# A change to a kernel

A Trainium2 kernel in raw Bass. Each change is traced through the code before it is run; then its result is given, and at the end why.

## The inputs

From the reference program:

~~~python
kernel_name = 'mk_perceiver_d1_seqx_r2_9a9650'
~~~

The reference program's inputs, by name, type and shape:

~~~text
x: float32 [16, 64, 512]
ctx_768: float32 [16, 1601, 384]
L0_xattn_ln1_g: float32 [512]
L0_xattn_ln1_b: float32 [512]
L0_xattn_ln2_g: float32 [384]
L0_xattn_ln2_b: float32 [384]
L0_xattn_Wq: float32 [512, 512]
L0_xattn_bq: float32 [512]
L0_xattn_Wk: float32 [384, 512]
L0_xattn_bk: float32 [512]
L0_xattn_Wv: float32 [384, 512]
L0_xattn_bv: float32 [512]
L0_xattn_Wo: float32 [512, 512]
L0_xattn_bo: float32 [512]
L0_attn_Wq: float32 [512, 512]
L0_attn_bq: float32 [512]
L0_attn_Wk: float32 [512, 512]
L0_attn_bk: float32 [512]
L0_attn_Wv: float32 [512, 512]
L0_attn_bv: float32 [512]
L0_attn_Wo: float32 [512, 512]
L0_attn_bo: float32 [512]
L0_attn_rel_emb: float32 [1023, 32]
L0_ffn_W1: float32 [2048, 512]
L0_ffn_b1: float32 [2048]
L0_ffn_W2: float32 [512, 2048]
L0_ffn_b2: float32 [512]
~~~

## The kernel

This version passes the check below. Parts that the changes do not touch are left out, as marked.

~~~python
from contextlib import ExitStack
import concourse.bass as bass
from concourse import mybir
F32 = mybir.dt.float32
F16 = mybir.dt.float16
ALU = mybir.AluOpType
ACT = mybir.ActivationFunctionType
AX = mybir.AxisListType
P = 128
VEC_KEYS = (("xattn_ln1_g", 512), ("xattn_bq", 512), ("xattn_bk", 512), ("xattn_bv", 512), ("attn_bq", 512), ("attn_bk", 512),
            ("ffn_b1", 2048), ("xattn_ln2_g", 384))
def build_program(nc, A, out):
    NT = A["nat"].shape[0]
    D = A["x"].shape[1]
    DC = A["nat"].shape[5]
    E = D
    L = P // 2
    KD, KC, KE = D // P, DC // P, E // P
    FT = A["nat"].shape[1] * 2
    TAIL = A["nat_tail"].shape[1]
    NJ = FT + 1
    NG = FT // 2
    CW = 512
    NCH = FT * P // CW
    NK = FT * P + TAIL
    KF = A["wf"].shape[0]
# ... lines 27 to 36 left out
    with ctx:
# ... lines 38 to 42 left out
        S = [s_ps[:, 512 * i:512 * (i + 1)] for i in range(4)]
# ... lines 44 to 46 left out
        area = sb("area", [P, AREA // 4])
        def carve(at, shape, dt=F32):
            size = 1
            for n in shape[1:]:
                size *= n
            size *= mybir.dt.size(dt)
            assert at % 4 == 0 and at + size <= AREA, (at, size)
            v = area[0:shape[0], at // 4:(at + size + 3) // 4]
            v = v if dt == F32 else v.bitcast(dt)
            if len(shape) > 2:
                letters = "abcde"[:len(shape) - 1]
                v = v.rearrange(f"p ({' '.join(letters)}) -> p {' '.join(letters)}", **{l: n for l, n in zip(letters[1:], shape[2:])})
            return v, at + (size + 3) // 4 * 4
        at = 0
        ones_f, at = carve(at, [P, P])
        ident_f, at = carve(at, [P, P])
        minus_half, at = carve(at, [P, 16])
        x_sb, at = carve(at, [P, NT, D])
# ... lines 65 to 69 left out
        vec, at = carve(at, [P, NVEC])
        def col(key, c, n=1):
            return vec[:, VEC[key] + c:VEC[key] + c + n]
        small, at = carve(at, [P, 160])
        wqk, at = carve(at, [P, KD, DC + 2])
        xwvo, at = carve(at, [P, KC, D])
        rows3, at = carve(at, [P, 3, D])
        xbias, abo, fb2 = rows3[:, 0, :], rows3[:, 1, :], rows3[:, 2, :]
        abv, at = carve(at, [P, D // 2])
        relT, at = carve(at, [P, REL])
        AW_AT = at
        aw = []
        for _ in range(4):
            v, at = carve(at, [P, KD, D])
            aw.append(v)
        awq, awk, awv, awo = aw
        AW_END = at
        at = AW_AT
        wkT, at = carve(at, [P, KE, DC + 2])
        wqT, at = carve(at, [P, KE, D])
        rows_gb, at = carve(at, [P, 2, DC])
        wvT, at = carve(at, [P, KE, DC])
        wo, at = carve(at, [P, KE, D])
        assert at <= AW_END
        at = AW_END
        y, at = carve(at, [P, D])
        yn, at = carve(at, [P, D])
        zn = yn
        wrow, at = carve(at, [P, D])
        yT, at = carve(at, [P, KD, P])
        q2T, at = carve(at, [P, KD, P])
        k2T, at = carve(at, [P, KD, P])
        v2, at = carve(at, [P, 2, D // 2])
        GS_AT = at
        gs, at = carve(at, [P, H, REL])
        ssb, at = carve(at, [P, H, L])
        psb = ssb
        a_sb, _ = carve(GS_AT, [P, KC, P])
        yTx, _ = carve(GS_AT + 6144, [P, KD, P])
        b1row, _ = carve(GS_AT, [P, D])
        junk, _ = carve(GS_AT + 2048, [P, D])
        xvo_bias, _ = carve(GS_AT + 4096, [P, D])
        RSK_AT = at
        rsk, at = carve(at, [P, H, L])
        const_sum, _ = carve(RSK_AT, [P, DC + 2])
        mean_sum, _ = carve(RSK_AT, [P, D])
        bias_sum, _ = carve(RSK_AT + 4 * D, [P, D])
        ptT, at = carve(at, [P, HP, P])
        ctxT, at = carve(at, [P, KD, P])
        rows16, at = carve(at, [P, 5, H])
        st = []
        for _ in range(2):
            v, at = carve(at, [P, NI, 6])
            st.append(v)
        dm, at = carve(at, [P, NI])
        vs, at = carve(at, [P, NI])
        ve, at = carve(at, [P, NI])
        rs = []
        for _ in range(2):
# ... lines 129 to 131 left out
        for _ in range(2):
# ... lines 133 to 135 left out
        spread, at = carve(at, [P, NJ, P])
        sc, at = carve(at, [P, NK])
        Z_AT = at
        zt, _ = carve(at, [P, NT, 2, KD, P], F16)
        at += (NT - 2) * 4 * KD * P
        kt_first, _ = carve(Z_AT, [P, 2, KC, CW])
        assert 8 * KC * CW <= (NT - 2) * 4 * KD * P
        pT = []
        cnat, _ = carve(at, [P, DC])
        cT, _ = carve(at + 4 * 4 * P, [P, KC, P])
        for _ in range(2):
# ... lines 147 to 150 left out
        nat, at = carve(at, [P, NJ, 2, DC])
        KT_AT = at
        kt = []
        for _ in range(2):
            v, at = carve(at, [P, 2, KC, CW])
            kt.append(v)
        KT_END = at
        kt_tail, at = carve(at, [P, 2, KC, TAIL])
        wf16, at = carve(NAT_AT, [P, KF, 2, CW], F16)
        assert at <= KT_AT
        at = KT_AT
        wraw, wneg, gf, gh, gl = [], [], [], [], []
        for _ in range(4):
            v, at = carve(at, [P, 2, CW])
            wraw.append(v)
        for _ in range(2):
# ... lines 167 to 170 left out
        for _ in range(2):
# ... lines 172 to 174 left out
        at = RB_AT
        for _ in range(3):
# ... lines 177 to 179 left out
            gl.append(v)
        assert at <= Z_AT
        def sm(a, n=1):
            return small[:, a:a + n]
        STATX, MVX, VEX, RSX = 0, 6, 8, 9
        STAT1, MV1, VE1, RS1, STAT2, MV2, VE2, RS2 = 10, 16, 18, 19, 20, 26, 28, 29
        WSCALE, WTHR, WNTHR, BMAX, FS, FINV, BEXP, BMX = 30, 32, 34, 36, 37, 38, 39, 40
        KSC, SV, TV, KB, SSUM, G2D, UC, CC, CQ = 44, 48, 52, 56, 60, 64, 68, 72, 74
# ... lines 188 to 194 stand in the diff
        names += ("key_stats dm_done vs_done d2_done var_ready rs_ready factors_spread rb_ps chunk_scored scores_taken chunk_scaled pair_max "
                  "max_shifted exp_bias_ready exp_done pt_turned pt_taken tile_weighted sums_added reciprocal_ready "
                  "context_scaled context_turned cT_taken").split()
        names += ("xattn_ps xattn_taken ln1_stats ln1_moments ln1_var ln1_rstd y_ready abo_added y_turned yT_taken q_ps q_taken k_ps "
                  "k_taken v_ps v_taken relative_ps relative_taken").split()
        names += ("att_scores_ps clip_done radd_done rowmax_done rowsub_done rowexp_done rowsum_done row_scale_step probs_ready "
                  "probs_turned probs_taken values_ps values_taken att_out_ps att_out_taken ln2_stats ln2_moments ln2_var ln2_rstd "
                  "z_ready fb2_added z_turned z_high_ready z_low_ready").split()
        names += ("wsum_done small_ps b1_ps b1_step b1_max_step small_step wthr_ready neg_done ternary_done hidden_ps gelu_done gelu_high "
                  "gelu_low ffn_step ffn_out_ps out_ready").split()
# ... lines 205 to 235 left out
        def _(sp):
            def load_nat(p, k):
                if p:
                    sp.wait_ge(s["tile_weighted"], NJ * (p - 1) + min(2 * k + 2, NJ))
                if k < NG:
                    sp.dma_start(nat[:, 2 * k:2 * k + 2, :, :], A["nat"][p, k]).then_inc(nat_loaded[k], 16)
                else:
                    sp.dma_start(nat[0:TAIL, FT, :, :], A["nat_tail"][p]).then_inc(nat_loaded[k], 16)
            def load_kt(p, ch):
                if ch == NCH:
                    at_least(sp, s["chunk_scored"], 4 * (p - 1) + PLACE[NCH] + 1)
                    sp.dma_start(kt_tail, A["kt_tail"][p]).then_inc(s["kt_tail_loaded"], 16)
                    return
                if (p, ch) not in SLOT:
                    at_least(sp, s["chunk_scored"], 4 * p)
                    sp.dma_start(kt_first, A["kt"][p, ch]).then_inc(s["kt_first_loaded"], 16)
                    return
                i = SLOT[p, ch]
                if i >= 2:
                    q, c = RING[i - 2]
                    sp.wait_ge(s["chunk_scored"], 4 * q + PLACE[c] + 1)
                sp.dma_start(kt[i % 2], A["kt"][p, ch]).then_inc(kt_loaded[i % 2], 16)
            def load_x(t):
                sp.dma_start(x_sb[:, t, :], A["x"][t * P:(t + 1) * P, :]).then_inc(x_loaded[t % 2], 16)
            def load_wm(i):
                at_least(sp, s["wsum_done"], i - 1)
                sp.dma_start(wm[i % 2], A["wf"][i // 2, :, i % 2, :]).then_inc(wm_loaded[i % 2], 16)
            def load_w(f):
                if f >= 4:
                    sp.wait_ge(s["ternary_done"], 2 * (f - 3))
                sp.dma_start(wraw[f % 4], A["wf"][f]).then_inc(wraw_loaded[f % 4], 16)
            sp.dma_start(rows_gb.rearrange("p a b -> p (a b)"), A["rows_gb"].partition_broadcast(P)).then_inc(s["rows_loaded"], 16)
            for e in range(KE):
                sp.dma_start(wkT[:, e, 0:DC], A["wkT"][:, e, :]).then_inc(wk_loaded[e], 16)
                if e == 0:
# ... lines 271 to 276 stand in the diff
            load_kt(0, 1)
            load_nat(0, 1)
            load_kt(0, NCH)
            load_kt(0, 2)
            for k in range(2, 4):
                load_nat(0, k)
            sp.dma_start(wvT, A["wvT"]).then_inc(s["wvo_loaded"], 16)
# ... lines 284 to 290 stand in the diff
            load_kt(1, 0)
            load_kt(1, 1)
            load_kt(1, NCH)
            load_kt(1, 2)
            sp.dma_start(rows3.rearrange("p a b -> p (a b)"), A["rows3"].partition_broadcast(P)).then_inc(s["bias_loaded"], 16)
            sp.dma_start(relT, A["relT"]).then_inc(s["rel_loaded"], 16)
            for o in range(2):
                sp.dma_start(abv[o * L:(o + 1) * L, :], A["abv"][o].partition_broadcast(L)).then_inc(s["abv_loaded"], 16)
            def step(n):
                wms, following = magnitudes(n), magnitudes(n + 1)
                more = n + 1 < NT
                for k in range(NG + 1):
                    if more:
                        load_nat(n + 1, k)
                    if k in (1, 3, NG) and (1, 3, NG).index(k) + 2 < len(wms):
# ... lines 306 to 312 stand in the diff
                if more and n:
                    load_kt(n + 1, 2)
                if len(wms) > 5:
                    load_wm(wms[5])
                if n + 2 < NT:
                    load_kt(n + 2, 0)
                    if n == 0:
                        load_kt(n + 2, 1)
                    load_kt(n + 2, NCH)
                    if n:
# ... lines 323 to 328 stand in the diff
            for f in range(KF):
                load_w(f)
            for t in range(NT):
                sp.wait_ge(s["out_ready"], t + 1)
                sp.dma_start(out[t * P:(t + 1) * P, :], x_sb[:, t, :]).then_inc(s["stored"], 16)
            sp.wait_ge(s["stored"], 16 * NT)
        @block.gpsimd
        def _(pool):
# ... lines 337 to 339 left out
            pool.affine_select(out=ident_f, in_=ones_f, compare_op=ALU.is_equal, fill=0.0, base=0, pattern=[[-1, P]],
                               channel_multiplier=1).then_inc(s["ident_ready"], 1)
            def x_norm(t):
                pool.wait_ge(s["xs_var"], t + 1)
                pool.tensor_tensor(sm(RSX), sm(VEX), minus_half[:, 0:1], ALU.pow).then_inc(s["xs_rstd"], 1)
                pool.wait_ge(s["xs_rstd"], t + 1)
                at_least(pool, s["cq_sum"], t)
                pool.tensor_scalar(y, x_sb[:, t, :], sm(MVX), sm(RSX), ALU.subtract, ALU.mult).then_inc(s["xs_normed"], 1)
            def key_offsets(t):
                if t == 0:
                    pool.wait_ge(s["wrow_ready"], 1)
                pool.wait_ge(s["x_turned"], t + 1)
                pool.tensor_tensor(y, y, wrow, ALU.mult).then_inc(s["cq_terms"], 1)
            def x_bias(t):
                pool.wait_ge(s["mean_ready"], 1)
                pool.wait_ge(s["xs_normed"], t + 1)
                pool.tensor_tensor(x_sb[:, t, :], x_sb[:, t, :], xbias, ALU.add).then_inc(s["x_biased"], 1)
# ... lines 357 to 364 left out
            def radd(t):
                pool.wait_ge(s["clip_done"], t + 1)
                pool.wait_ge(s["skew_loaded"], 32 * (t + 1))
                pool.tensor_tensor(ssb, ssb, rsk, ALU.add).then_inc(s["radd_done"], 1)
# ... lines 369 to 371 left out
            def add_fb2(r):
                pool.wait_ge(s["z_ready"], r + 1)
                pool.tensor_tensor(x_sb[:, r, :], x_sb[:, r, :], fb2, ALU.add).then_inc(s["fb2_added"], 1)
            def add_abo(p):
                pool.wait_ge(s["y_ready"], p + 1)
                pool.tensor_tensor(x_sb[:, p, :], x_sb[:, p, :], abo, ALU.add).then_inc(s["abo_added"], 1)
            def neg(f):
                if f == 0:
                    pool.wait_ge(s["wthr_ready"], 2)
                pool.wait_ge(wraw_loaded[f % 4], 16 * (f // 4 + 1))
                at_least(pool, s["ternary_done"], 2 * (f - 3))
                for w in range(2):
# ... lines 384 to 401 stand in the diff
                if r is not None:
                    probs_scale(r)
                if more:
                    x_bias(p + 1)
                    if r is not None:
                        row_rstd(r, "ln2_var", "ln2_rstd", VE2, RS2)
# ... lines 408 to 415 stand in the diff
                row_rstd(p, "ln1_var", "ln1_rstd", VE1, RS1)
                if n == 0:
                    rstd(p + 1, 1)
                add_abo(p)
                if t is not None and t < LAST_T - 1:
                    radd(t)
            for n in range(NT):
                step(n)
# ... lines 424 to 435 left out
        def _(act):
            act.wait_ge(s["vec_loaded"], 16)
            act.wait_ge(s["x_turned"], 1)
            act.copy(yTx.rearrange("p a b -> p (a b)"), W[2][:, :]).then_inc(s["yTx_out"], 1)
            for c in range(KD):
                act.wait_ge(s["wqk_ps"], c + 1)
                act.activation(wqk[:, c, :], S[c][:, 0:DC + 2], ACT.Identity, bias=0.0, scale=col("xattn_ln1_g", c)).then_inc(s["wqk_ready"], 1)
            def yTx_out(t):
                act.wait_ge(s["x_turned"], t + 1)
                act.copy(yTx.rearrange("p a b -> p (a b)"), W[2][:, :]).then_inc(s["yTx_out"], 1)
            def a_out(t):
# ... lines 447 to 452 stand in the diff
                act.wait_ge(s["cq_terms"], t + 1)
                at_least(act, s["cq_done"], t)
                act.activation(y, y, ACT.Identity, bias=0.0, scale=1.0, accum_out=sm(CQR)).then_inc(s["cq_sum"], 1)
                act.wait_ge(s["cq_sum"], t + 1)
                act.activation(sm(CQ + t), sm(CQR), ACT.Identity, bias=sm(CC), scale=1.0).then_inc(s["cq_done"], 1)
            def spread_factors(p, g):
                n, m = group(g)
                act.wait_ge(s["rs_ready"], 2 * p + (1 if g < 2 else 2))
# ... lines 461 to 463 left out
            def value_out(m):
                act.wait_ge(s["xvo_ps"], m + 1)
                act.copy(xwvo[:, m, :], S[m]).then_inc(s["xvo_taken"], 1)
            def scores_out(p, ch):
                n = CW if ch < NCH else TAIL
                act.wait_ge(s["chunk_scored"], 4 * p + PLACE[ch] + 1)
# ... lines 470 to 498 left out
            def skew_store(t):
                act.wait_ge(s["relative_taken"], HC * (t + 1))
                act.dma_start(skew, gs.rearrange("p h r -> p (h r)")).then_inc(s["skew_stored"], 16)
            def skew_load(t):
                act.wait_ge(s["skew_stored"], 16 * (t + 1))
                at_least(act, s["radd_done"], t)
                for v in range(2):
                    src = bass.AP(tensor=skew.tensor, offset=v * L * H * REL + L - 1, ap=[[H * REL - 1, L], [REL, H], [1, L]])
                    act.dma_start(rsk[v * L:(v + 1) * L, :, :], src).then_inc(s["skew_loaded"], 16)
# ... lines 508 to 523 left out
                act.wait_ge(wm_loaded[i % 2], 16 * (i // 2 + 1))
                act.activation(wm[i % 2], wm[i % 2], ACT.Abs, bias=0.0, scale=1.0, accum_out=sm(WSUM + i % 2 * KF + i // 2)).then_inc(s["wsum_done"], 1)
            act.wait_ge(s["const_ps"], 1)
            act.copy(sm(UC, KC), W[0][:, 0:KC]).then_inc(s["const_taken"], 1)
            act.copy(sm(CC), W[0][:, KC:KC + 1]).then_inc(s["const_taken"], 1)
            a_out(0)
            act.wait_ge(s["wrow_ps"], 1)
            act.copy(wrow, W[1][:, :]).then_inc(s["wrow_ready"], 1)
            scores_out(0, 0)
# ... lines 533 to 542 stand in the diff
                p, t, r = stages(n)
                wms = magnitudes(n)
                more = p + 1 < NT
                if t is not None:
                    q_out(t)
# ... lines 548 to 553 stand in the diff
                    row_exp(r)
                if t is not None:
                    k_out(t)
                    g_out(t)
                    skew_store(t)
                for i in wms[0:2]:
                    magnitude(i)
                context_scale(p)
                if r is not None:
# ... lines 563 to 577 stand in the diff
                if more:
                    spread_factors(p + 1, 0)
                    spread_factors(p + 1, 1)
                if r is not None and more:
                    z_out(r)
                if more:
                    scores_out(p + 1, ORDER[1])
                    scores_out(p + 1, ORDER[2])
                yT_out(p)
                if more:
# ... lines 588 to 627 left out
        def _(pe):
            pe.wait_ge(s["ident_ready"], 1)
# ... lines 630 to 633 left out
                pe.wait_ge(wq_loaded[e], 16)
                pe.wait_ge(s["k_ready"], e + 1)
                for c in range(KD):
                    ins = pe.matmul(S[c][:, 0:DC + 2], wqT[:, e, c * P:(c + 1) * P], wkT[:, e, :], start=(e == 0), stop=(e == KE - 1))
                    if e == KE - 1:
                        ins.then_inc(s["wqk_ps"], 1)
            def bias_max():
                pe.wait_ge(s["b1_max_step"], 2)
# ... lines 642 to 652 stand in the diff
            def a_rows(t):
                pe.wait_ge(s["yTx_out"], t + 1)
                if t == 0:
                    pe.wait_ge(s["wqk_ready"], KD)
                for m in range(KC):
                    for c in range(KD):
                        ins = pe.matmul(W[2][:, m * P:(m + 1) * P], wqk[:, c, m * P:(m + 1) * P], yTx[:, c, :], start=(c == 0), stop=(c == KD - 1))
                ins.then_inc(s["a_ps"], 1)
            def key_factors(p):
                for g in range(4):
# ... lines 663 to 665 left out
                        at_least(pe, s["xattn_taken"], p)
                        if p == LAST_T:
                            pe.wait_ge(s["small_step"], 6)
                    if g == 1:
                        at_least(pe, s["pt_taken"], 4 * p)
                        at_least(pe, s["v_taken"], p - 1)
                        at_least(pe, s["z_low_ready"], p - 2)
                        if p == 0:
# ... lines 674 to 680 stand in the diff
                        dst = W[g][:, i * P:(i + 1) * P] if g < 3 else S[3][:, 0:TAIL]
                        ins = pe.transpose(dst, spread[0:m, 4 * g + i, :], ident_f[0:m, 0:m])
                    ins.then_inc(s["rb_ps"], 1)
            def scores(p, ch):
                n = CW if ch < NCH else TAIL
                if ch == 0:
                    pe.wait_ge(s["a_ready"], KC * (p + 1))
                    at_least(pe, s["clip_done"], p - 1)
                if p == 0:
                    pe.wait_ge(s["wqk_ready"], KD)
                if p == 1:
                    pe.wait_ge(s["xvo_taken"], min(ch + 1, KC))
                    if ch == NCH:
                        pe.wait_ge(s["centered"], KC)
# ... lines 695 to 698 left out
                elif ch < NCH:
                    pe.wait_ge(s["kt_first_loaded"], 16 * (p + 1))
                    x = kt_first
                else:
                    pe.wait_ge(s["kt_tail_loaded"], 16 * (p + 1))
                    x = kt_tail
                for c in range(KC):
                    for u in range(2):
                        ins = pe.matmul(S[ch][u * L:(u + 1) * L, 0:n], a_sb[:, c, u * L:(u + 1) * L], x[:, u, c, :], start=(c == 0), stop=(c == KC - 1))
                ins.then_inc(s["chunk_scored"], 1)
# ... lines 709 to 715 stand in the diff
                        ins = pe.matmul(U[:, m * P:(m + 1) * P], awq[:, c, m * P:(m + 1) * P], yT[:, c, :], start=(c == 0), stop=(c == KD - 1))
                ins.then_inc(s["q_ps"], 1)
            def k_rows(t):
                if t < LAST_T:
                    pe.wait_ge(s["chunk_scaled"], 4 * (t + 1) + 1)
                else:
                    pe.wait_ge(s["att_out_taken"], t - 1)
                for m in range(KD):
# ... lines 724 to 742 left out
            def relative(t):
# ... lines 744 to 747 left out
                if t == 0:
                    pe.wait_ge(s["rel_loaded"], 16)
# ... lines 750 to 785 left out
            def values(t):
                if t == 0:
                    pe.wait_ge(s["pt_taken"], 4 * (t + 2))
                else:
                    pe.wait_ge(s["values_taken"], 2 * t)
                for v in range(2):
                    for c in range(KD):
                        w = awv[:, c, :].rearrange("p (c o n) -> p o c n", o=2, n=P)
                        for o in range(2):
                            ins = pe.matmul(W[1][o * L:(o + 1) * L, v * (D // 2):(v + 1) * (D // 2)], yT[:, c, v * L:(v + 1) * L], w[:, o, :, :],
                                            start=(c == 0), stop=(c == KD - 1))
# ... lines 797 to 802 stand in the diff
                ins.then_inc(s["att_out_ps"], 1)
            def turn_context(p):
                pe.wait_ge(s["context_scaled"], p + 1)
                for c in range(KC):
                    ins = pe.transpose(U[:, c * P:(c + 1) * P], cnat[:, c * P:(c + 1) * P], ident_f)
                ins.then_inc(s["context_turned"], 1)
            def xattn_o(p):
                pe.wait_ge(s["cT_taken"], p + 1)
                if p < LAST_T:
                    at_least(pe, s["att_out_taken"], p - 1)
                if p == 0:
                    pe.wait_ge(s["centered"], KC)
                    pe.wait_ge(s["vbias_taken"], 1)
# ... lines 816 to 820 left out
                for c in range(KC):
                    ins = pe.matmul(dst[:, :], cT[:, c, :], xwvo[:, c, :], start=(c == 0), stop=(c == KC - 1))
# ... lines 823 to 849 left out
            def y_turn(t):
                pe.wait_ge(s["y_ready"], t + 1)
                pe.wait_ge(s["a_ready"], KC * min(t + 2, NT))
# ... lines 853 to 862 left out
            x_turn(0)
            fold_qk(KE - 1)
            bias_max()
            pe.wait_ge(s["t_ready"], KE + 1)
            for m in range(KC):
                pe.matmul(W[0][:, m:m + 1], const_sum[:, m * P:(m + 1) * P], ones_f[:, 0:1], start=True, stop=True)
            pe.matmul(W[0][:, KC:KC + 1], const_sum[:, DC:DC + 1].to_broadcast([P, P]), ones_f[:, 0:1], start=True, stop=True).then_inc(s["const_ps"], 1)
            a_rows(0)
            for c in range(KD):
                ins = pe.matmul(W[1][:, c * P:(c + 1) * P], wqk[:, c, DC:DC + 1].to_broadcast([P, P]), ident_f, start=True, stop=True)
# ... lines 873 to 878 stand in the diff
                for m in ms:
                    for e in range(KE):
                        ins = pe.matmul(S[m], wvT[:, e, m * P:(m + 1) * P], wo[:, e, :], start=(e == 0), stop=(e == KE - 1))
                    ins.then_inc(s["xvo_ps"], 1)
            def value_mean():
                pe.wait_ge(s["g2d_ready"], KC + 1)
                pe.wait_ge(s["chunk_scaled"], 4)
                pe.matmul(S[3], ones_f, mean_sum, start=True, stop=True).then_inc(s["center_ps"], 1)
            def value_bias():
                pe.wait_ge(s["sv_ready"], KE + 1)
                pe.wait_ge(s["chunk_scaled"], 1)
                pe.matmul(W[0][:, :], ones_f, bias_sum, start=True, stop=True).then_inc(s["vbias_ps"], 1)
            def step(n):
                p, t, r = stages(n)
                more = p + 1 < NT
# ... lines 894 to 903 stand in the diff
                if t is not None:
                    relative(t)
                turn_probs(p, 1)
                weighted(p, 0)
                turn_probs(p, 2)
                weighted(p, 1)
                if n == 0:
                    value_bias()
                turn_probs(p, 3)
                weighted(p, 2)
                weighted(p, 3)
                if r is not None:
                    att_turn(r)
                if t is not None:
                    att_scores(t)
                if n == 0:
                    value_mean()
# ... lines 921 to 933 stand in the diff
                if more:
                    scores(p + 1, ORDER[0])
                    xattn_o(p)
                    if r is not None:
                        z_turn(r)
                if more:
                    scores(p + 1, ORDER[1])
                    scores(p + 1, ORDER[2])
# ... lines 942 to 944 left out
                if more:
# ... lines 946 to 1006 left out
        def _(dve):
# ... lines 1008 to 1020 left out
            def bias_scale():
                INT = mybir.dt.int32
                dve.wait_ge(s["b1_ps"], 2)
                link(dve.tensor_scalar(sm(BEXP), U[:, P:P + 1], float(D), None, ALU.add), 1)
                link(dve.tensor_scalar(sm(BEXP).bitcast(INT), sm(BEXP).bitcast(INT), 0x7F800000, None, ALU.bitwise_and), 2)
                link(dve.tensor_scalar(sm(FS).bitcast(INT), sm(BEXP).bitcast(INT), -1.0, float((127 + 14 + 127) << 23), ALU.mult, ALU.add), 3)
                link(dve.tensor_scalar(sm(FINV).bitcast(INT), sm(BEXP).bitcast(INT), 1.0, float(-(14 << 23)), ALU.mult, ALU.add), 4)
            def small_values():
                dve.wait_ge(s["small_ps"], 1)
                for w in range(2):
                    link(dve.tensor_reduce(sm(WSCALE + w), W[0][:, KF * w:KF * (w + 1)], AX.X, ALU.add), 5 + w)
# ... lines 1032 to 1037 left out
            for e in range(KE):
                at_least(dve, s["k_dot"], e)
                dve.wait_ge(wk_loaded[e], 16)
                dve.tensor_tensor_reduce(jk, wkT[:, e, 0:DC], b2row, 1.0, 0.0, ALU.mult, ALU.add, sm(KB + e)).then_inc(s["k_dot"], 1)
                dve.wait_ge(s["k_dot"], e + 1)
                dve.tensor_scalar(wkT[:, e, DC:DC + 1], sm(KB + e), col("xattn_bk", e), SCALE, ALU.add, ALU.mult).then_inc(s["k_scaled"], 1)
                dve.tensor_tensor_reduce(wkT[:, e, 0:DC], wkT[:, e, 0:DC], g2row, SCALE, 0.0, ALU.mult, ALU.add, sm(SSUM + e)).then_inc(s["k_scaled"], 1)
# ... lines 1045 to 1048 left out
            def x_stats(t):
                dve.wait_ge(x_loaded[t % 2], 16 * (t // 2 + 1))
                dve.bn_stats(sm(STATX, 6), x_sb[:, t, :]).then_inc(s["xs_stats"], 1)
                dve.wait_ge(s["xs_stats"], t + 1)
                at_least(dve, s["xs_normed"], t)
                dve.bn_aggr(sm(MVX, 2), sm(STATX, 6)).then_inc(s["xs_moments"], 1)
                dve.wait_ge(s["xs_moments"], t + 1)
                dve.tensor_scalar(sm(VEX), sm(MVX + 1), 1.0 + EPS, EPS * EPS, ALU.mult, ALU.add).then_inc(s["xs_var"], 1)
            def key_stats(p, k):
                b = p % 2
                if p == 0 and k == 0:
                    dve.wait_ge(s["padding_set"], 2)
                dve.wait_ge(nat_loaded[k], 16 * (p + 1))
                for j in (2 * k, 2 * k + 1):
                    m = P if j < FT else TAIL
                    if j < NJ:
                        for u in range(2):
                            dve.bn_stats(st[b][0:m, 2 * j + u, :], nat[0:m, j, u, :]).then_inc(s["key_stats"], 1)
                if k in (3, NG):
                    half = k // NG
                    sl = slice(0, 16) if half == 0 else slice(16, NI)
                    i = 2 * p + half
                    dve.wait_ge(s["key_stats"], NI * p + sl.stop)
                    at_least(dve, s["rs_ready"], i - 1)
                    dve.tensor_tensor(dm[:, sl], st[b][:, sl, 1], st[b][:, sl, 4], ALU.subtract).then_inc(s["dm_done"], 1)
                    dve.scalar_tensor_tensor(out=vs[:, sl], in0=st[b][:, sl, 2], scalar=DC * EPS, in1=st[b][:, sl, 5], op0=ALU.add,
                                             op1=ALU.add).then_inc(s["vs_done"], 1)
                    dve.wait_ge(s["dm_done"], i + 1)
                    dve.scalar_tensor_tensor(out=dm[:, sl], in0=dm[:, sl], scalar=0.25, in1=dm[:, sl], op0=ALU.mult,
                                             op1=ALU.mult).then_inc(s["d2_done"], 1)
                    dve.wait_ge(s["vs_done"], i + 1)
                    dve.wait_ge(s["d2_done"], i + 1)
                    dve.scalar_tensor_tensor(out=ve[:, sl], in0=vs[:, sl], scalar=1.0 / DC, in1=dm[:, sl], op0=ALU.mult,
                                             op1=ALU.add).then_inc(s["var_ready"], 1)
            bias_max()
            x_stats(0)
# ... lines 1085 to 1087 left out
            for e in range(KE):
                dve.wait_ge(s["k_dot"], KE + e)
                dve.tensor_tensor_reduce(junk, wqT[:, e, :], b1row, 1.0, 0.0, ALU.mult, ALU.add, sm(TV + e)).then_inc(s["k_dot"], 1)
            dve.wait_ge(s["k_dot"], 2 * KE)
            dve.tensor_tensor(sm(TV, KE), sm(TV, KE), col("xattn_bq", 0, KE), ALU.add).then_inc(s["t_ready"], 1)
            dve.wait_ge(s["t_ready"], 1)
            dve.tensor_scalar(const_sum, wkT[:, 0, :], sm(TV), None, ALU.mult).then_inc(s["t_ready"], 1)
            for e in range(1, KE):
                dve.wait_ge(s["t_ready"], e + 1)
                dve.scalar_tensor_tensor(out=const_sum, in0=wkT[:, e, :], scalar=sm(TV + e), in1=const_sum, op0=ALU.mult,
# ... lines 1098 to 1105 stand in the diff
            def scale_scores(p, ch):
                n = CW if ch < NCH else TAIL
                src = W[ch] if ch < NCH else S[3]
                dve.wait_ge(s["rb_ps"], 4 * p + ch + 1)
                dve.wait_ge(s["scores_taken"], 4 * p + PLACE[ch] + 1)
                dve.tensor_tensor_reduce(sc[:, chunk(ch)], src[:, 0:n], sc[:, chunk(ch)], 1.0, -3.0e38, ALU.mult, ALU.max,
                                         sm(MX + ch)).then_inc(s["chunk_scaled"], 1)
            def exp_bias(p):
# ... lines 1114 to 1117 left out
                dve.tensor_scalar(sm(MQ), sm(MONE), sm(CQ + p), None, ALU.add).then_inc(s["max_shifted"], 1)
# ... lines 1119 to 1127 left out
            def reciprocal(p):
                dve.wait_ge(s["exp_done"], 3 * (p + 1))
                dve.tensor_reduce(sm(ZT), sm(ZS, 3), AX.X, ALU.add).then_inc(s["sums_added"], 1)
# ... lines 1131 to 1136 left out
            def row_shift(t):
                if t >= LAST_T - 1:
                    dve.wait_ge(s["clip_done"], t + 1)
                    dve.wait_ge(s["skew_loaded"], 32 * (t + 1))
                    dve.tensor_tensor(ssb, ssb, rsk, ALU.add).then_inc(s["radd_done"], 1)
# ... lines 1142 to 1145 left out
            def row_scale(t):
                dve.wait_ge(s["rowexp_done"], t + 1)
                dve.tensor_reduce(rows16[:, 1, :], psb, AX.X, ALU.add).then_inc(s["rowsum_done"], 1)
# ... lines 1149 to 1153 left out
                dve.tensor_scalar(rows16[:, 3, :], rows16[:, 3, :], 1e-8, None, ALU.add).then_inc(s["row_scale_step"], 1)
# ... lines 1155 to 1161 left out
            def v_out(t):
                dve.wait_ge(s["v_ps"], t + 1)
                if t == 0:
                    dve.wait_ge(s["abv_loaded"], 32)
                at_least(dve, s["values_ps"], t)
                dve.tensor_tensor(v2, W[1][:, :].rearrange("p (v x) -> p v x", v=2), abv.unsqueeze(1).to_broadcast([P, 2, D // 2]),
                                  ALU.add).then_inc(s["v_taken"], 1)
            def row_moments(t, src, stat, mvc, vec_, names):
# ... lines 1170 to 1174 left out
                dve.tensor_scalar(sm(vec_), sm(mvc + 1), EPS, None, ALU.add).then_inc(s[c_], 1)
            def x1_sum(t):
# ... lines 1177 to 1180 left out
                dve.tensor_tensor(x, x, src[:, :], ALU.add).then_inc(s["xattn_taken"], 1)
# ... lines 1182 to 1188 left out
            def x2_sum(t):
# ... lines 1190 to 1193 left out
                dve.tensor_tensor(x, x, src[:, :], ALU.add).then_inc(s["att_out_taken"], 1)
# ... lines 1195 to 1213 left out
            def value_dots():
                dve.wait_ge(s["wvo_loaded"], 32)
                for e in range(KE):
                    dve.wait_ge(s["k_dot"], 2 * KE + e)
                    dve.tensor_tensor_reduce(jk, wvT[:, e, :], b2row, 1.0, 0.0, ALU.mult, ALU.add, sm(SV + e)).then_inc(s["k_dot"], 1)
                dve.wait_ge(s["k_dot"], 3 * KE)
                dve.tensor_tensor(sm(SV, KE), sm(SV, KE), col("xattn_bv", 0, KE), ALU.add).then_inc(s["sv_ready"], 1)
                dve.wait_ge(s["sv_ready"], 1)
                dve.tensor_scalar(bias_sum, wo[:, 0, :], sm(SV), None, ALU.mult).then_inc(s["sv_ready"], 1)
                for e in range(1, KE):
                    dve.wait_ge(s["sv_ready"], e + 1)
                    dve.scalar_tensor_tensor(out=bias_sum, in0=wo[:, e, :], scalar=sm(SV + e), in1=bias_sum, op0=ALU.mult,
                                             op1=ALU.add).then_inc(s["sv_ready"], 1)
            def value_means():
                dve.wait_ge(s["g2d_ready"], 1)
                dve.wait_ge(s["xvo_taken"], 1)
                dve.tensor_scalar(mean_sum, xwvo[:, 0, :], sm(G2D), None, ALU.mult).then_inc(s["g2d_ready"], 1)
                for m in range(1, KC):
                    dve.wait_ge(s["xvo_taken"], m + 1)
                    dve.wait_ge(s["g2d_ready"], m + 1)
                    dve.scalar_tensor_tensor(out=mean_sum, in0=xwvo[:, m, :], scalar=sm(G2D + m), in1=mean_sum, op0=ALU.mult,
                                             op1=ALU.add).then_inc(s["g2d_ready"], 1)
            def value_center():
                dve.wait_ge(s["center_ps"], 1)
                for m in range(KC):
                    dve.scalar_tensor_tensor(out=xwvo[:, m, :], in0=xwvo[:, m, :], scalar=col("xattn_ln2_g", m), in1=S[3], op0=ALU.mult,
                                             op1=ALU.subtract).then_inc(s["centered"], 1)
            def step(n):
                p, t, r = stages(n)
                more = p + 1 < NT
                def stats(k):
                    if more:
                        key_stats(p + 1, k)
# ... lines 1247 to 1264 stand in the diff
                if not more:
                    return
                stats(0)
                if n == 0:
                    value_center()
                stats(1)
                if t is not None:
                    clip(t)
# ... lines 1273 to 1328 left out
            def result(t):
# ... lines 1330 to 1332 left out
                dve.scalar_tensor_tensor(out=x, in0=S[t % 4], scalar=sm(FINV), in1=x, op0=ALU.mult, op1=ALU.add).then_inc(s["out_ready"], 1)
# ... lines 1334 to 1353 left out
def kernel(**inputs):
# ... lines 1355 to 1360 left out
    B, S, DC = ctx.shape
# ... lines 1362 to 1375 left out
    arrays = {
# ... lines 1377 to 1385 left out
        "aw": _np.stack([by_rows(n["L0_attn_" + k]) for k in ("Wq", "Wk", "Wv", "Wo")]),
        "wf": _np.stack([w1, w2], axis=2),
        "vec": _np.concatenate([n["L0_" + k].reshape(-1, P).T for k, _ in VEC_KEYS], axis=1),
# ... lines 1389 to 1403 left out
~~~

## The check

Each version is built for the chip and then run in the instruction-level simulator with its race detector on. The run must end, and the outputs must be finite and agree with the reference within bounds. A version can fail by a data race, a semaphore race, a deadlock, NaN or inf, wrong values, a read of memory that it has not written, or a refusal by the build. The simulator fills memory that was never written with NaN and refuses most reads of bytes that still belong to an earlier tile. The race detector takes semaphore waits and drains, with what follows from them, as order. Queue order serves between TensorE's matmuls and transposes, except in the row-tile case below; on another engine it does not order a compute instruction's write after an earlier compute instruction's read, whatever the distance. It also counts as data races, when nothing orders them, two engines on one PSUM bank and 32-partition quadrant, reads included; two matmuls from different row tiles of one tiling mode into one bank and quadrant; and two Pool instructions in which different Q7 cores both read or both write the same 16 partitions, the cores being counted from each operand's start partition. A wait on an engine's compute instruction covers its earlier compute instructions. Most reads of SBUF or PSUM bytes last written under another tensor's name are refused, padding included.

## Change 1, to the kernel above

~~~diff
--- before.py
+++ after.py
@@ -188,7 +188,7 @@
         MX, MONE, MQ, EB, ZS, ZT, RZ, CQR, WSUM = 84, 88, 89, 90, 91, 95, 96, 97, 100
         skew = nc.dram_tensor("skew", (P, H * REL), F32, kind="Internal").ap()
         names = ("consts_ready ident_ready padding_set rows_loaded b1_loaded vec_loaded wvo_loaded bias_loaded "
-                 "rel_loaded dense_loaded abv_loaded kt_tail_loaded kt_first_loaded skew_stored skew_loaded stored").split()
+                 "rel_loaded dense_loaded awo_loaded abv_loaded kt_tail_loaded kt_first_loaded skew_stored skew_loaded stored").split()
         names += ("k_dot k_scaled k_ready t_ready sv_ready ksc_ready g2d_ready wqk_ps wqk_ready const_ps const_taken wrow_ps "
                   "wrow_ready xvo_ps xvo_taken center_ps centered vbias_ps vbias_taken x_biased mean_ready").split()
         names += "xs_stats xs_moments xs_var xs_rstd xs_normed x_turned yTx_out a_ps a_ready cq_terms cq_sum cq_done".split()
@@ -271,6 +271,7 @@
                     sp.dma_start(vec, A["vec"]).then_inc(s["vec_loaded"], 16)
                 sp.dma_start(wqT[:, e, :], A["wqT"][:, e, :]).then_inc(wq_loaded[e], 16)
             load_x(0)
+            load_x(1)
             sp.dma_start(b1row, A["b1row"].partition_broadcast(P)).then_inc(s["b1_loaded"], 16)
             load_kt(0, 0)
             load_nat(0, 0)
@@ -284,7 +285,6 @@
             sp.dma_start(wo, A["wo"]).then_inc(s["wvo_loaded"], 16)
             for k in range(4, NG + 1):
                 load_nat(0, k)
-            load_x(1)
             sp.wait_ge(s["wqk_ps"], KD)
             sp.wait_ge(s["const_ps"], 1)
             sp.dma_start(awq, A["aw"][0]).then_inc(s["dense_loaded"], 16)
@@ -306,7 +306,7 @@
                         load_wm(wms[(1, 3, NG).index(k) + 2])
                 if n == 0:
                     sp.wait_ge(s["vbias_ps"], 1)
-                    for i in range(1, 4):
+                    for i in range(1, 3):
                         sp.dma_start(aw[i], A["aw"][i]).then_inc(s["dense_loaded"], 16)
                 if n + 2 < NT:
                     load_x(n + 2)
@@ -323,6 +323,8 @@
                         load_kt(n + 2, 1)
                 for i in following[0:2]:
                     load_wm(i)
+                if n == 0:
+                    sp.dma_start(awo, A["aw"][3]).then_inc(s["awo_loaded"], 16)
             for n in range(NT):
                 step(n)
             sp.wait_ge(s["chunk_scored"], 4 * NT)
@@ -384,18 +386,20 @@
                     pool.tensor_scalar(wneg[f % 4][:, w, :], wraw[f % 4][:, w, :], sm(WNTHR + w), None, ALU.is_lt).then_inc(s["neg_done"], 1)
             x_norm(0)
             key_offsets(0)
+            x_norm(1)
             rstd(0, 0)
             rstd(0, 1)
+            key_offsets(1)
             def step(n):
                 p, t, r = stages(n)
                 more = p + 1 < NT
-                if more:
+                if n == 0:
+                    pool.wait_ge(s["bias_loaded"], 16)
+                    pool.wait_ge(s["vbias_taken"], 1)
+                    pool.tensor_tensor(xbias, xbias, xvo_bias, ALU.add).then_inc(s["mean_ready"], 1)
+                    x_bias(0)
+                elif more:
                     x_norm(p + 1)
-                    if n == 0:
-                        pool.wait_ge(s["bias_loaded"], 16)
-                        pool.wait_ge(s["vbias_taken"], 1)
-                        pool.tensor_tensor(xbias, xbias, xvo_bias, ALU.add).then_inc(s["mean_ready"], 1)
-                        x_bias(0)
                 if not more:
                     for f in range(4):
                         neg(f)
@@ -408,8 +412,8 @@
                         add_fb2(r)
                 if more:
                     rstd(p + 1, 0)
-                    key_offsets(p + 1)
                     if n:
+                        key_offsets(p + 1)
                         rstd(p + 1, 1)
                 else:
                     neg(4)
@@ -447,6 +451,8 @@
                 act.wait_ge(s["a_ps"], t + 1)
                 if t == 0:
                     act.wait_ge(s["const_taken"], 2)
+                else:
+                    act.wait_ge(s["chunk_scored"], 4 * t)
                 for m in range(KC):
                     act.activation(a_sb[:, m, :], W[2][:, m * P:(m + 1) * P], ACT.Identity, bias=sm(UC + m), scale=1.0).then_inc(s["a_ready"], 1)
             def key_offset_sums(t):
@@ -533,10 +539,12 @@
             key_offset_sums(0)
             for ch in ORDER[1:]:
                 scores_out(0, ch)
+            yTx_out(1)
             spread_factors(0, 0)
             spread_factors(0, 1)
-            for m in range(KC - 1):
-                value_out(m)
+            value_out(0)
+            a_out(1)
+            value_out(1)
             spread_factors(0, 2)
             spread_factors(0, 3)
             def step(n):
@@ -548,6 +556,7 @@
                 exps(p)
                 if n == 0:
                     value_out(KC - 1)
+                    key_offset_sums(1)
                     act.wait_ge(s["vbias_ps"], 1)
                     act.copy(xvo_bias, W[0][:, :]).then_inc(s["vbias_taken"], 1)
                 if r is not None:
@@ -563,15 +572,18 @@
                     probs_out(r)
                     ctx_out(r)
                 cT_out(p)
+                if n == 1:
+                    yTx_out(p + 1)
                 if t is not None:
                     skew_load(t)
-                if more:
+                if more and n > 1:
                     yTx_out(p + 1)
                 for i in wms[2:3]:
                     magnitude(i)
-                if more:
+                if more and n:
                     a_out(p + 1)
                     key_offset_sums(p + 1)
+                if more:
                     scores_out(p + 1, 0)
                 for i in wms[3:4]:
                     magnitude(i)
@@ -642,11 +654,13 @@
                 pe.matmul(U[:, P:P + 2], ones_f[0:1, :], small[0:1, BMX:BMX + 2], start=True, stop=True).then_inc(s["b1_ps"], 1)
             def x_turn(t):
                 pe.wait_ge(s["xs_normed"], t + 1)
-                if t:
+                if t == 0:
+                    pe.wait_ge(s["ident_ready"], 1)
+                elif t == 1:
+                    pe.wait_ge(s["a_ready"], KC)
+                else:
                     pe.wait_ge(s["pt_taken"], 4 * (t - 1) + 3)
                     at_least(pe, s["probs_taken"], 2 * (t - 2))
-                else:
-                    pe.wait_ge(s["ident_ready"], 1)
                 for c in range(KD):
                     ins = pe.transpose(W[2][:, c * P:(c + 1) * P], y[:, c * P:(c + 1) * P], ident_f)
                 ins.then_inc(s["x_turned"], 1)
@@ -674,7 +688,7 @@
                             pe.wait_ge(s["wrow_ready"], 1)
                     if g == 2:
                         at_least(pe, s["yT_taken"], p)
-                        pe.wait_ge(s["a_ready"], KC * (p + 1))
+                        pe.wait_ge(s["a_ready"], KC * max(p + 1, 2))
                     if g == 3:
                         pe.wait_ge(s["scores_taken"], 4 * p + 4)
                     for i in range(n):
@@ -709,7 +723,7 @@
             def q_rows(t):
                 pe.wait_ge(s["yT_taken"], t + 1)
                 if t == 0:
-                    pe.wait_ge(s["dense_loaded"], 16 * 4)
+                    pe.wait_ge(s["dense_loaded"], 16 * 3)
                 pe.wait_ge(s["cT_taken"], t + 1)
                 for m in range(KD):
                     for c in range(KD):
@@ -797,6 +811,8 @@
                 ins.then_inc(s["v_ps"], 1)
             def att_o(r):
                 pe.wait_ge(s["values_taken"], 2 * (r + 1))
+                if r == 0:
+                    pe.wait_ge(s["awo_loaded"], 16)
                 dst = W[0] if r < LAST_T else W[1]
                 for c in range(KD):
                     ins = pe.matmul(dst[:, :], ctxT[:, c, :], awo[:, c, :], start=(c == 0), stop=(c == KD - 1))
@@ -873,6 +889,7 @@
             ins.then_inc(s["wrow_ps"], 1)
             for ch in ORDER:
                 scores(0, ch)
+            x_turn(1)
             def value_product(ms):
                 pe.wait_ge(s["wvo_loaded"], 32)
                 pe.wait_ge(s["scores_taken"], 4)
@@ -894,10 +911,12 @@
                 if t is not None:
                     q_rows(t)
                 if n == 0:
-                    value_product(range(KC - 1))
+                    value_product((0,))
+                    a_rows(1)
+                    value_product((1,))
                 key_factors(p)
                 if n == 0:
-                    value_product(range(KC - 1, KC))
+                    value_product((2,))
                 if t is not None:
                     k_rows(t)
                 turn_probs(p, 0)
@@ -921,13 +940,13 @@
                 if r is not None:
                     att_values(r)
                 turn_context(p)
-                if more:
+                if more and n:
                     x_turn(p + 1)
                 if not more:
                     xattn_o(p)
                 if r is not None:
                     att_o(r)
-                if more:
+                if more and n:
                     a_rows(p + 1)
                 if t is not None:
                     values(t)
@@ -1098,8 +1117,9 @@
                                          op1=ALU.add).then_inc(s["t_ready"], 1)
             dve.tensor_scalar(sm(KSC, KD), col("attn_bk", 0, KD), DH ** -0.5, None, ALU.mult).then_inc(s["ksc_ready"], 1)
             dve.tensor_scalar(sm(G2D, KC), col("xattn_ln2_g", 0, KC), 1.0 / DC, None, ALU.mult).then_inc(s["g2d_ready"], 1)
-            for k in range(2):
-                key_stats(0, k)
+            key_stats(0, 0)
+            x_stats(1)
+            key_stats(0, 1)
             bias_scale()
             for k in range(2, NG + 1):
                 key_stats(0, k)
@@ -1247,18 +1267,17 @@
                 for ch in range(4):
                     scale_scores(p, ch)
                 exp_bias(p)
-                if n == 0:
-                    value_dots()
                 if r is not None:
                     row_shift(r)
-                if more:
+                if more and n:
                     x_stats(p + 1)
-                if n == 0:
-                    value_means()
                 pt_scale(p, 0)
                 if r is not None:
                     row_scale(r)
                 pt_scale(p, 1)
+                if n == 0:
+                    value_dots()
+                    value_means()
                 reciprocal(p)
                 pt_scale(p, 2)
                 pt_scale(p, 3)
~~~

### Trace

1. The diff in order.
   - Names: adds semaphore `awo_loaded`.
   - SP: `load_x(1)` moves up behind `load_x(0)`; `aw[1]`, `aw[2]` stay on `dense_loaded`; `awo` loads at the end of step 0 on its own semaphore.
   - Pool: `x_norm(1)` and `key_offsets(1)` run before the loop (buffer `y`); step 0 keeps only the `xbias` sum and `x_bias(0)`.
   - Act: `a_out(t>0)` waits `chunk_scored`; `yTx_out(1)`, `a_out(1)` and `key_offset_sums(1)` move forward; for n == 1 `yTx_out(p + 1)` stands before `skew_load(t)`.
   - PE: `x_turn(1)` follows `scores(0, ch)` with a new wait; `a_rows(1)` goes between value products; the g == 2 wait becomes `KC * max(p + 1, 2)`; `q_rows` waits 48; `att_o` waits `awo_loaded`.
   - DVE: `x_stats(1)` comes early; `value_dots` and `value_means` follow `pt_scale(p, 1)`.

2. Weights. `dense_loaded` receives awq, awk and awv, so 3 × 16 = 48, and `q_rows(0)` waits 48. Does any reader of `awo` start early? The printed reader is `att_o`, which at r == 0 waits `awo_loaded` 16. The `awo` DMA overlays the setup weights, but it is issued on SP behind `sp.wait_ge(s["vbias_ps"], 1)`. `value_bias` follows all three value products on PE and waits `sv_ready` KE + 1, which follows the DVE reads of `wo`. That closes it.

3. W[2] (one PSUM bank) for row tile 1. `x_turn(1)` waits `a_ready` KC = 3, so `a_out(0)` has read the bank. `yTx_out(1)` waits `x_turned` 2. `a_rows(1)` waits `yTx_out` 2 before writing W[2]. `a_out(1)` waits `a_ps` 2 and `chunk_scored` 4, so `a_sb` is no longer read by `scores(0, …)`. Does `key_factors(0)` g == 2 overwrite W[2] too soon? It waits `KC * max(1, 2)` = 6, reached only after `a_out(1)`. Closed.

4. Buffer `y` for tile 1. `x_norm(1)` waits `cq_sum` 1, after Act's reading of the first `y`. `key_offsets(1)` waits `x_turned` 2; `key_offset_sums(1)` waits `cq_terms` 2; `x_norm(2)` in step 1 waits `cq_sum` 2. The statistics columns are guarded by `at_least(dve, s["xs_normed"], t)` before `bn_aggr`. Every reuse has a wait.

5. Is there a cycle around the start? Pool holds `rstd(0, 0)` behind `x_norm(1)`, which needs `key_offset_sums(0)` on Act. That needs `key_offsets(0)`, earlier on Pool, and `scores_out(0, 0)`, which needs PE scores and their loads. `yTx_out(1)` needs `x_turn(1)`, behind the four scores. Act's `spread_factors(0, 0)` then needs `rs_ready`, given by Pool before `key_offsets(1)`. Act takes `value_out(0)`, `a_out(1)`, `value_out(1)`, and PE issues product 0, `a_rows(1)`, product 1: the same order. No cycle shows.

6. DVE in step 0. `value_means` waits `xvo_taken` up to 3; `value_out(2)` follows `exps(0)` on Act, and product 2 follows `key_factors(0)` on PE. `value_bias` on PE waits `sv_ready`, from `value_dots`, now after `pt_scale(0, 1)`. Before it PE runs `turn_probs(0, 2)` and `weighted(0, 1)`, which by their places need the first two pT tiles; their bodies are left out. Nothing printed makes a cycle.

7. The n == 1 hunk on Act: does `yTx` share bytes with anything that `skew_load` protected? `yTx, _ = carve(GS_AT + 6144, [P, KD, P])` covers 6144 to 8192 from GS_AT, with KD = 4. `gs` starts at GS_AT with shape [P, H, REL]. H's line is left out, but it can be bounded: `rows16` suggests 16 heads. The skew read needs indices up to 2L − 2 = 126, so REL is at least 127, and 16 × 127 × 4 = 8128 bytes. So `gs` covers 0 to at least 8128 and contains nearly all of `yTx`. With H = 8 and REL near 127, `yTx` would instead lie over `rsk`, and the earlier order, which wrote `yTx` after loading `rsk` and before its add, would have destroyed `rsk`. The passing code therefore agrees with 16.

8. Who reads `gs`? `act.dma_start(skew, gs.rearrange("p h r -> p (h r)")).then_inc(s["skew_stored"], 16)`. The only printed wait on that completion is in `skew_load`: `act.wait_ge(s["skew_stored"], 16 * (t + 1))`. Before the change Act ran `skew_load(t)` and then `yTx_out(p + 1)`, so that wait also guarded the overwrite of `gs`.

9. Step 1 by hand, with p = 1, t = 0 and r None (by the pipeline's stage pattern). Act runs `k_out(0)`, `g_out(0)`, `skew_store(0)`, the magnitudes, `context_scale(1)`, `cT_out(1)`, then `yTx_out(2)`, and only then `skew_load(0)`. `yTx_out(2)` waits `x_turned` 3 and writes 6144 to 8192. The DMA reading `gs` may still be in flight: it is asynchronous, and the Trainium skill page "DMA: Bandwidth & Descriptors" makes the completion semaphore the ordering. Issue on Act orders only its start.

10. Could `x_turned` 3 imply `skew_stored` 16 by another path? `x_turn(2)` waits `xs_normed` 3, `pt_taken` 4 × 1 + 3 = 7 and, through `at_least`, `probs_taken` 0. `x_norm(2)` waits `xs_var` 3 and `cq_sum` 2. PE stands behind `turn_context(1)`, which waits `context_scaled` 2 from Act, and that follows only the issue of the store. `radd(0)` waits `skew_loaded`, which comes after `yTx_out(2)` on Act, so it cannot be a precursor. Some PE bodies are left out, but none of the printed lines carries this completion. The write to `yTx` and the DMA read of `gs` stay unordered.

11. Later trips: n ≥ 2 puts `yTx_out(p + 1)` behind `skew_load(t)`, so the wait on `skew_stored` guards it. In step 0 t is None and no store exists. The exposure is step 1 alone. `a_out(2)` comes after `skew_load(0)` and so is covered.

12. Weighing: the waits for the moved tile-1 work hold, with no cycle found. The one fault is the Act write of `yTx` in step 1 over `gs` while the skew store has not been waited for. The pair is unordered on every schedule, and a race detector that takes semaphore waits and drains, with what follows from them, as order should report it before any value check. The expected result is a data race.

Verdict before the run: it fails with a data race (chance of passing: 7 in 100).

### Result

The version failed with a data race.

~~~text
RaceCondition: Single-core race (core 0)
WRITE(area) without proper synchronization with prior op READ(area) that updates skew_stored to 16, but this WRITE only waited on skew_stored >= 0. The prior op is SDMA packets on HWDGE queue of Activation (qActDynamicHW) engines 0,1,2,3,4,5,6,7,8,9,10,11,12,13,14,15 (#0 on engine 0).
Prior Instruction I-760 : ACT DMACopy wait:S[relative_taken]>=4 out=[dt.float32@skew_set:[[2048, 128], [1, 2048]]] in=[dt.float32@area_set+21347:[[53120, 128], [1, 2048]]] queue=qActDynamicHW mode=Copy oob_is_err=True cce_op=AluOpType.bypass single_packet=False ant_dge_precooked=True  update:S[skew_stored]+=16
Current Instruction I-771 : ACT TensorCopy wait:S[x_turned]>=3 out=[dt.float32@area_set+22883:[[53120, 128], [1, 512]]] in=[dt.float32@w_ps2_set:[[512, 128], [1, 512]]]  update:S[yTx_out]++1
~~~

## Trying a fix

Steps 8 to 10 found it. I-760 is `skew_store(0)`, reading 2048 columns from 21347; I-771 is `yTx_out(2)`, writing 512 from 22883, inside them, having waited only `x_turned` 3. The repair must supply `skew_stored` 16 before that copy, while leaving it ahead of `skew_load(0)`.

~~~diff
--- before.py
+++ after.py
@@ -574,4 +574,5 @@
                 cT_out(p)
                 if n == 1:
+                    act.wait_ge(s["skew_stored"], 16 * (t + 1))
                     yTx_out(p + 1)
                 if t is not None:
~~~

At n == 1, t is 0, so the wait asks for 16, the full completion of the store, before `yTx` is written. The store is issued earlier on Act and needs nothing that follows, so no cycle arises, and `skew_load(0)` merely repeats the count. The remaining risk is a later fault that this race hid, in left-out bodies or at the new `awo_loaded` load. Steps from n == 2 keep their old Act order, which makes a pass likely. Chance of passing: 88 in 100.

The patched version passed the check.

The run confirms that a wait on `skew_stored` closes the race and that no later fault was hidden, in the simulator; the patched version was not run on a chip. The patch cures the fault. It gives up the overlap of `yTx_out(2)` with the store's completion. "The repair must supply `skew_stored` 16" is too strong: a place for `yTx` outside `gs` would also end the conflict.

## Why change 1 failed

The rule, drawn from the Trainium skill's page "DMA: Bandwidth & Descriptors": a compute engine's overwrite of a DMA's source must be ordered after the DMA has finished reading it, as the arrival of its full completion count shows; issuing the DMA earlier on the same engine does not order it. Before the change, `skew_load(t)` stood first on Act, and its opening wait protected the overlay. A chip would be exposed too: the store could send `yTx` values into `skew`. Whether its timing meets that is not run.

The trace in hindsight. Steps 8 to 10 decided it, and they hold: the only printed wait on `skew_stored` is in `skew_load`, and no printed path to `x_turned` 3 carries that completion. Step 1 is wrong that Pool's step 0 keeps only the `xbias` sum and `x_bias(0)`: it also runs `x_bias(1)`, `rstd(1, 0)`, `row_rstd(0, "ln1_var", "ln1_rstd", VE1, RS1)`, `rstd(1, 1)` and `add_abo(0)`, which does not touch the fault. Step 7 rested on left-out values of H and REL and guessed 16 heads. The message settles the overlap: the store reads 8192 bytes per partition, so `yTx` at 6144 to 8192 is wholly inside. Step 9 took t = 0 from the left-out `stages`; the counts in the message fit it. Steps 6 and 10 left unseen PE bodies open; for step 10 the reported race closes that doubt. The pass of the patched version supports steps 2 to 6 in the simulator.

To carry over. When a write to an overlaid buffer is moved ahead of another call on its engine, check whether that call held the wait on a DMA's completion that freed the shared bytes.
